# Filler matmuls on the tensor engine during the first entry, and a later start for the second entry's staged sums on GpSimd

A Trainium2 kernel in raw Bass, reviewed for correctness before it was run.

## The reference

~~~python
import numpy as np
import jax
import jax.numpy as jnp
def _softmax(x, axis=-1):
    return jax.nn.softmax(x, axis=axis)
def _gelu(x):
    return jax.nn.gelu(x, approximate=True)
def _silu(x):
    return jax.nn.silu(x)
def _sigmoid(x):
    return jax.nn.sigmoid(x)
def _layernorm(x, axis=-1, eps=1e-05):
    m = jnp.mean(x, axis=axis, keepdims=True)
    v = jnp.var(x, axis=axis, keepdims=True)
    return (x - m) / jnp.sqrt(v + eps)
def _scatter_add(tgt, idx, src, axis=0):
    return tgt.at[idx].add(src)
def _segment_sum(src, seg, n):
    return jax.ops.segment_sum(src, seg, n)
kernel_name = 'mk_flamingo_gated_d1_seqx_r4_1fc376'
def setup_inputs(seed: int=0):
    np.random.seed(seed)
    _w = jnp.asarray
    def _rec_inputs():
        import jax
        import jax.numpy as jnp
        _rk = jax.random.key(seed)
        x = -0.0002928 + 1 * jax.random.normal(jax.random.fold_in(_rk, 1), (16, 128, 1024), jnp.float32)
        _lenS = 128 - jax.random.randint(jax.random.fold_in(_rk, 7), (16,), 0, max(1, 128 // 4) + 1, jnp.int32)
        _lenS2 = 128 - jax.random.randint(jax.random.fold_in(_rk, 8), (16,), 0, max(1, 128 // 4) + 1, jnp.int32)
        _ctx_4096P = jax.random.normal(jax.random.fold_in(_rk, 11), (16, 16, 1024), jnp.float32)
        _ctx_4096c = jax.random.dirichlet(jax.random.fold_in(_rk, 511), 0.3 * jnp.ones((16,), jnp.float32), (16, 128))
        _ctx_4096t = jnp.einsum('bsk,bkd->bsd', _ctx_4096c, _ctx_4096P)
        _ctx_4096t = _ctx_4096t * jax.lax.rsqrt(jnp.mean(jnp.square(_ctx_4096t)) + 1e-12) * 0.953939
        ctx_4096 = -2.8382e-05 + 0.999851 * (_ctx_4096t + 0.3 * jax.random.normal(jax.random.fold_in(_rk, 611), (16, 128, 1024), jnp.float32))
        _validS = jnp.arange(128)[None, :] < _lenS[:, None]
        _validS2 = jnp.arange(128)[None, :] < _lenS2[:, None]
        _causal = jnp.tril(jnp.ones((128, 128), dtype=bool))
        mask_1x1xSxS2_ff0 = jnp.where(jnp.ones((1, 1, 128, 128), dtype=bool), 0.0, -1000000000.0).astype(jnp.float32)
        _g = jax.random.normal(jax.random.fold_in(_rk, 9001), (2, 1), jnp.float32)
        _g = jnp.sign(_g) * jnp.maximum(jnp.abs(_g), 1.0) + (_g == 0) * 1.0
        g_xattn = _g[0]
        g_ffn = _g[1]
        return (x, ctx_4096, mask_1x1xSxS2_ff0, g_xattn, g_ffn)
    x, ctx_4096, mask_1x1xSxS2_ff0, g_xattn, g_ffn = _rec_inputs()
    def _L0_xattn_setup():
        import jax, jax.numpy as jnp
        import numpy as np
        NUM_HEADS = 32
        NUM_KV_HEADS = 8
        HEAD_DIM = 128
        HIDDEN = 1024
        EPS = 1e-05
        def rmsnorm(x, w, eps=EPS):
            xf = x.astype(jnp.float32)
            var = jnp.mean(xf * xf, axis=-1, keepdims=True)
            return w * (xf * jax.lax.rsqrt(var + eps)).astype(x.dtype)
        key = jax.random.key(seed)
        ks = jax.random.split(key, 10)
        B, Q, KV = (1, 256, 1601)
        s = 1.0 / np.sqrt(HIDDEN)
        return {'hidden_states': jax.random.normal(ks[0], (B, Q, HIDDEN), jnp.float32), 'cross_attention_states': jax.random.normal(ks[1], (B, KV, HIDDEN), jnp.float32), 'attention_mask': jnp.zeros((B, 1, Q, KV), jnp.float32), 'q_proj_w': jax.random.normal(ks[2], (NUM_HEADS * HEAD_DIM, HIDDEN), jnp.float32) * s, 'k_proj_w': jax.random.normal(ks[3], (NUM_KV_HEADS * HEAD_DIM, HIDDEN), jnp.float32) * s, 'v_proj_w': jax.random.normal(ks[4], (NUM_KV_HEADS * HEAD_DIM, HIDDEN), jnp.float32) * s, 'o_proj_w': jax.random.normal(ks[5], (HIDDEN, NUM_HEADS * HEAD_DIM), jnp.float32) * s, 'q_norm_w': jnp.ones((HEAD_DIM,), jnp.float32), 'k_norm_w': jnp.ones((HEAD_DIM,), jnp.float32)}
    _L0_xattn_all = _L0_xattn_setup()
    _L0_xattn_in = {k: v for k, v in _L0_xattn_all.items() if k in ('q_proj_w', 'k_proj_w', 'v_proj_w', 'o_proj_w', 'q_norm_w', 'k_norm_w')}
    del _L0_xattn_all
    def _L0_ffn_setup():
        import jax, jax.numpy as jnp
        import numpy as np
        BATCH, SEQ, D = (2, 512, 1024)
        K, TOPK, RANK = (64, 16, 16)
        ALPHA = 32.0
        SCALING = ALPHA / RANK
        key = jax.random.key(seed)
        k1, k2, k3, k4 = jax.random.split(key, 4)
        x = jax.random.normal(k1, (BATCH, SEQ, D), dtype=jnp.float32)
        A = jax.random.normal(k2, (K, RANK, D), dtype=jnp.float32) * 0.02
        B = jax.random.normal(k3, (K, D, RANK), dtype=jnp.float32) * 0.02
        Wr = jax.random.normal(k4, (K, D), dtype=jnp.float32) * 0.02
        return {'x': x, 'A': A, 'B': B, 'Wr': Wr}
    _L0_ffn_all = _L0_ffn_setup()
    _L0_ffn_in = {k: v for k, v in _L0_ffn_all.items() if k in ('A', 'B', 'Wr')}
    del _L0_ffn_all
    return {'x': x, 'ctx_4096': ctx_4096, 'mask_1x1xSxS2_ff0': mask_1x1xSxS2_ff0, 'g_xattn': g_xattn, 'g_ffn': g_ffn, 'L0_xattn_q_proj_w': _L0_xattn_in['q_proj_w'], 'L0_xattn_k_proj_w': _L0_xattn_in['k_proj_w'], 'L0_xattn_v_proj_w': _L0_xattn_in['v_proj_w'], 'L0_xattn_o_proj_w': _L0_xattn_in['o_proj_w'], 'L0_xattn_q_norm_w': _L0_xattn_in['q_norm_w'], 'L0_xattn_k_norm_w': _L0_xattn_in['k_norm_w'], 'L0_ffn_A': _L0_ffn_in['A'], 'L0_ffn_B': _L0_ffn_in['B'], 'L0_ffn_Wr': _L0_ffn_in['Wr']}
def reference(x, ctx_4096, mask_1x1xSxS2_ff0, g_xattn, g_ffn, L0_xattn_q_proj_w, L0_xattn_k_proj_w, L0_xattn_v_proj_w, L0_xattn_o_proj_w, L0_xattn_q_norm_w, L0_xattn_k_norm_w, L0_ffn_A, L0_ffn_B, L0_ffn_Wr):
    import jax
    import jax.numpy as jnp
    def _L0_xattn_ref(hidden_states, cross_attention_states, attention_mask, q_proj_w, k_proj_w, v_proj_w, o_proj_w, q_norm_w, k_norm_w):
        import jax, jax.numpy as jnp
        import numpy as np
        NUM_HEADS = 32
        NUM_KV_HEADS = 8
        HEAD_DIM = 128
        HIDDEN = 1024
        EPS = 1e-05
        def rmsnorm(x, w, eps=EPS):
            xf = x.astype(jnp.float32)
            var = jnp.mean(xf * xf, axis=-1, keepdims=True)
            return w * (xf * jax.lax.rsqrt(var + eps)).astype(x.dtype)
        B, Q, _ = hidden_states.shape
        KV = cross_attention_states.shape[1]
        n_rep = NUM_HEADS // NUM_KV_HEADS
        q = (hidden_states @ q_proj_w.T).reshape(B, Q, NUM_HEADS, HEAD_DIM).transpose(0, 2, 1, 3)
        k = (cross_attention_states @ k_proj_w.T).reshape(B, KV, NUM_KV_HEADS, HEAD_DIM).transpose(0, 2, 1, 3)
        v = (cross_attention_states @ v_proj_w.T).reshape(B, KV, NUM_KV_HEADS, HEAD_DIM).transpose(0, 2, 1, 3)
        q = rmsnorm(q, q_norm_w)
        k = jnp.repeat(k, n_rep, axis=1)
        v = jnp.repeat(v, n_rep, axis=1)
        k = rmsnorm(k, k_norm_w)
        scale = 1.0 / np.sqrt(HEAD_DIM)
        scores = jnp.einsum('bhqd,bhkd->bhqk', q, k) * scale + attention_mask
        attn = jax.nn.softmax(scores.astype(jnp.float32), axis=-1).astype(q.dtype)
        out = jnp.einsum('bhqk,bhkd->bhqd', attn, v)
        out = out.transpose(0, 2, 1, 3).reshape(B, Q, NUM_HEADS * HEAD_DIM)
        return out @ o_proj_w.T
    def _L0_ffn_ref(x, A, B, Wr):
        import jax, jax.numpy as jnp
        import numpy as np
        BATCH, SEQ, D = (2, 512, 1024)
        K, TOPK, RANK = (64, 16, 16)
        ALPHA = 32.0
        SCALING = ALPHA / RANK
        prefix = x.shape[:-1]
        xf = x.reshape(-1, x.shape[-1])
        N = xf.shape[0]
        scores = xf @ Wr.T
        top_vals, top_idx = jax.lax.top_k(scores, TOPK)
        gates = jax.nn.softmax(top_vals, axis=-1)
        G = jnp.zeros((N, K), xf.dtype).at[jnp.arange(N)[:, None], top_idx].set(gates)
        h = jnp.einsum('nd,krd->nkr', xf, A)
        out = jnp.einsum('nkr,kdr->nd', h * G[:, :, None], B)
        return (out * SCALING).reshape(*prefix, -1)
    x = x + jnp.tanh(g_xattn[0]) * _L0_xattn_ref(_layernorm(x, axis=-1), ctx_4096, mask_1x1xSxS2_ff0, L0_xattn_q_proj_w, L0_xattn_k_proj_w, L0_xattn_v_proj_w, L0_xattn_o_proj_w, L0_xattn_q_norm_w, L0_xattn_k_norm_w)
    x = x + jnp.tanh(g_ffn[0]) * _L0_ffn_ref(_layernorm(x, axis=-1), L0_ffn_A, L0_ffn_B, L0_ffn_Wr)
    return x
_drawn_inputs = setup_inputs
def setup_inputs(seed=0):
    import zlib
    import numpy as np
    out = dict(_drawn_inputs(seed))
    spreads = {'L0_xattn_q_norm_w': (1.0, 0.2), 'L0_xattn_k_norm_w': (1.0, 0.2)}
    factors = {'L0_ffn_Wr': 2.851}
    for name, (base, spread) in spreads.items():
        noise = np.random.default_rng([zlib.crc32(name.encode()), seed]).standard_normal(out[name].shape)
        drawn = base * np.exp(spread * noise) if base else spread * noise
        out[name] = jnp.asarray(drawn.astype(out[name].dtype))
    for name, factor in factors.items():
        out[name] = (out[name] * factor).astype(out[name].dtype)
    return out
~~~

## The kernel before

This version passed the check below.

Parts that the change does not touch are left out, as marked.

~~~python
import concourse.bass as bass
from concourse import mybir
from contextlib import ExitStack
FP32 = mybir.dt.float32
FP32R = mybir.dt.float32r
ALU = mybir.AluOpType
ACT = mybir.ActivationFunctionType
AX = mybir.AxisListType
P = 128
S = 128
BATCHES = 16
HIDDEN = 1024
HALF = 512
HEADS, KV_HEADS, HEAD_DIM = 32, 8, 128
EXPERTS, RANK, TOPK = 64, 16, 16
EPS = 1e-5
LOWEST = -3.0e38
PAIRS = 8
SEVEN = (0, 1, 2, 3, 4, 5, 6)
BANK_OF = (0, 1, 2, 3, 0, 2, 3)
KV0, QA0, O0, A0, B0, ENTRIES = 0, 16, 48, 80, 88, 96
class Entry:
# ... lines 23 to 36 left out
TAUS = 10
TOKEN_SETS = (2, 3)
AHEAD_SETS, AHEAD = (5, 6, 7), (0, 1, 2, 3)
LAST_AHEAD_SET = 9
FIRST_AHEAD_SETS = (1, 2)
FILL_POSITIONS = (2, 4, 5, 6, 7, 8, 9)
FILL_POSITIONS_AHEAD = (1, 2, 3, 4, 7, 8, 9)
class Plan:
    def __init__(self):
# ... lines 46 to 52 left out
        for entry in self.entries:
# ... lines 54 to 64 left out
            for k in self.a_order(e):
                fills += 1
                self.fill[e, k] = fills
                self.slot_free[e, k] = last_user.get(k, 0)
            for k in entry.ks:
                products += 1
# ... lines 71 to 88 left out
    def a_order(self, e):
# ... lines 90 to 92 left out
        return SEVEN if entry.ks else ()
    def t_fill(self, t, k):
        return 7 * t + self.t_order[t].index(k) + 1
    def next(self, e):
# ... lines 97 to 130 left out
class Declared:
    def __init__(self, nc, arrays):
        def arg(name):
            return nc.dram_tensor(f"in_{name}", arrays[name].shape, FP32, kind="ExternalInput").ap()
        def scratch(name, *shape):
            return nc.dram_tensor(name, shape, FP32).ap()
# ... lines 137 to 148 left out
        self.y = nc.dram_tensor("out_y", (BATCHES, S, HIDDEN), FP32, kind="ExternalOutput").ap()
# ... lines 150 to 170 left out
def build(nc, d):
    with ExitStack() as ctx:
        program(nc, d, Plan(), [ctx.enter_context(nc.psum_tensor(f"bank{i}", [P, 512], FP32)) for i in range(8)],
                lambda name: ctx.enter_context(nc.semaphore(name)), ctx)
def program(nc, d, plan, bank, sem, ctx):
    m = Sbuf(nc)
    t_hi, t_lo, t_raw = [], [], []
    for k in SEVEN:
        hi, lo, raw = m.pair(f"t{k}", [P, 4, HALF])
        t_hi.append(hi), t_lo.append(lo), t_raw.append(raw)
    s_hi_all, s_lo_all = m.put("s_hi", [P, 7, HALF], FP32R), m.put("s_lo", [P, 7, HALF], FP32R)
    s_hi, s_lo = [s_hi_all[:, k, :] for k in SEVEN], [s_lo_all[:, k, :] for k in SEVEN]
    staged = m.put("staged", [P, 7, HALF])
    ev, usum = m.put("ev", [P, HALF]), m.put("usum", [P, HALF])
# ... lines 185 to 256 left out
    again_in, b12_in = [sem(f"again_in{w}") for w in range(2)], sem("b12_in")
    t_hi_done, t_lo_done, t0_combo = sem("t_hi_done"), sem("t_lo_done"), sem("t0_combo")
    st_in, st12_in = sem("staged_in"), sem("staged12_in")
    s_sum, s_hi_done, s_lo_done = sem("s_sum"), sem("s_hi_done"), sem("s_lo_done")
# ... lines 261 to 288 left out
    CONSTS = 5
    GATE_STEPS = 10
# ... lines 291 to 298 left out
    def tiles_at(beat, table):
        found = []
        for i in range(PAIRS):
            at = beat - plan.beat0[A0 + i + 1]
            found += [(i, t) for t in table.get(at, ())]
        return found
    GATED_AT = {2: (0, 1), 4: (2,), 5: (3,)}
    COLUMNS_AT = {4: (0, 1), 6: (2,), 7: (3,)}
    COPIED_AT = {5: (0, 1), 7: (2,), 8: (3,)}
    OUT_AT = {8: (0,)}
# ... lines 309 to 312 left out
    COMBOS = ((2, 0), (3, 2), (0, 0), (1, 1))
    ADDED = ((2, 2, True), (3, 3, True), (0, 3, False), (1, 0, False))
    def combo_step(e, second):
        if 1 <= e <= 6:
            return None if second else (1, e - 1)
        slots = [(QA0 + n, s) for n in range(1, 30) if n not in (14, 15, 16) for s in (False, True)]
        u = slots.index((e, second)) if (e, second) in slots else 36
        return (2 + u // 6, u % 6) if u < 36 else None
# ... lines 321 to 337 left out
    def ahead_free():
        return max(plan.t_fill(AHEAD_SETS[-1], k) for k in AHEAD)
    def summed_at_turn(e):
        return plan.first_of_set[entries[e].tau] == e and entries[e].tau in (1, 2, 5, 6, 7, 8, 9) or e == B0 + 1
    def pair_of_output(i):
        return 7 - i
    RESULT = ((1, 1), (0, 0), (0, 1), (1, 0))
    @block.sync
    def _(sp):
# ... lines 347 to 367 left out
        def load_first_ahead(tau):
# ... lines 369 to 371 left out
            else:
                sp.wait_ge(t_lo_done, plan.t_fill(1, 0))
                sp.wait_ge(xt_out, 64)
                src = d.xt[0, 0].rearrange("a p c -> p a c")
# ... lines 376 to 379 left out
        def load_ahead(tau, k):
# ... lines 381 to 386 left out
            else:
                sp.wait_ge(t_lo_done, plan.t_fill(tau - 1, k))
            src = weights(tau, k)
            sp.dma_start(ahead[k][:, :, :], src).then_inc(ahead_in[k], 16)
# ... lines 391 to 448 left out
        def group_keys(y, blk):
            if y:
                sp.wait_ge(s_done, 8 * y - 2 if blk else 8 * y)
            else:
                sp.wait_ge(t_lo_done, plan.t_fill(2, 0))
            for w in range(2):
                if y == 0 and blk:
# ... lines 456 to 489 left out
        def router_weights_in():
            sp.wait_ge(t_lo_done, ahead_free())
            sp.dma_start(rw_raw[:, :, :, :], d.w_r).then_inc(rw_in, 16)
        def gated_out(beat):
# ... lines 494 to 496 left out
        def rows2_in(i):
            b = i % 2
            if i == 0:
                sp.wait_ge(t_lo_done, plan.t_fill(LAST_AHEAD_SET, 0))
                sp.wait_ge(f_out[0], 128)
                sp.wait_ge(f_out[1], 128)
# ... lines 503 to 612 left out
        for b in range(2):
            sp.wait_ge(y_out[b], 32 * 4)
    @block.tensor
    def _(pe):
        def part(e, k, at):
            entry, out = entries[e], bank[BANK_OF[k]]
            if at == 0:
                pe.wait_ge(s_lo_done, plan.fill[e, k])
                if plan.first_of_set[entry.tau] == e:
                    pe.wait_ge(t_lo_done, plan.t_fill(entry.tau, k))
                if plan.before[e, k]:
                    pe.wait_ge(taken[BANK_OF[k]], plan.before[e, k])
            w = k
            cols = slice(at * P, at * P + P)
            start = k < 4 and at == 0
            out, high, low = out[:, :], t_hi[k][:, at, :], t_lo[k][:, at, :]
            if entry.tau in TOKEN_SETS:
                out = out.rearrange("p (a c) -> p a c", a=4)
                high = t_hi[k][:, :, at * P:at * P + P]
                low = t_lo[k][:, :, at * P:at * P + P]
            nc.tensor.matmul(out, s_hi[w][:, cols], high, start=start, stop=False, skip_group_check=True)
            nc.tensor.matmul(out, s_hi[w][:, cols], low, start=False, stop=False, skip_group_check=True)
            done = nc.tensor.matmul(out, s_lo[w][:, cols], high, start=False, stop=at == 3, skip_group_check=True)
            if at == 3:
                done.then_inc(prod, 1)
# ... lines 638 to 640 left out
        def key_columns(e, w):
# ... lines 642 to 645 left out
            for g in range(4):
                done = nc.tensor.transpose(bank[4 + w][:, g * P:g * P + P], kn[w][:, g, :], ident[:, :])
            done.then_inc(kt_done, 1)
        def x_columns(t, half):
# ... lines 650 to 656 left out
            elif t % 2:
                pe.wait_ge(xo_act, 3 * u + 2)
            elif u:
                pe.wait_ge(xo_act, 3 * u)
            for i in range(4):
                at = (4 * half + i) * P
                done = nc.tensor.transpose(bank[6 + half][:, i * P:i * P + P], xr[t % 2][:, at:at + P], ident[:, :])
            done.then_inc(xt_done, 1)
        def query_rows(i):
            q, j = i // 4, i % 4
            k = (3, 5, 4, 6)[j]
            pe.wait_ge(taken[BANK_OF[k]], plan.after[QA0 + q, k])
            if i:
                pe.wait_ge(q_squared, i)
            else:
                pe.wait_ge(kt_copied, 32)
            for b in range(4):
                done = nc.tensor.transpose(bank[4][:, b * S:b * S + S], qt[j][:, b, :], ident[:, :])
            done.then_inc(qt_done, 1)
        def scores(i):
            q, j = i // 4, i % 4
            blk = 1 - j // 2
            pe.wait_ge(kg_in[blk], 16 * (q // 2 + 1))
            if i:
                pe.wait_ge(s_masked, i)
            else:
                pe.wait_ge(xo_dve, 16)
            for b in range(4):
                done = nc.tensor.matmul(bank[6][:, b * S:b * S + S], qt[j][:, b, :], kg[blk][:, b, :], start=True, stop=True)
            done.then_inc(s_done, 1)
        def probs_columns(i):
            pe.wait_ge(p_norm, i + 1)
            if i:
                pe.wait_ge(pt_lo_done, i)
            for b in range(4):
                done = nc.tensor.transpose(bank[5][:, b * S:b * S + S], pr[i % 3][:, b, :], ident[:, :])
            done.then_inc(pt_done, 1)
        def weighted_values(w):
            q, r = w // 4, w % 4
            blk, pair = 1 - r // 2, (w // 2) % 2
            pe.wait_ge(pt_lo_done, 4 * q + 2 * (r // 2) + 2)
            pe.wait_ge(v_lo_done, 2 * (q // 2) + (1 if blk else 2))
            if w:
                pe.wait_ge(ot_copied, w)
            else:
                pe.wait_ge(xo_act, 24)
            for i in range(2):
                a, out = 2 * (r % 2) + i, bank[7][:, i * 256:i * 256 + 256].rearrange("p (h q) -> p h q", h=2)
                heads = slice(2 * pair, 2 * pair + 2)
                nc.tensor.matmul(out, v_hi[blk][:, a, :], pt_hi[:, heads, a, :], start=True, stop=False)
                nc.tensor.matmul(out, v_hi[blk][:, a, :], pt_lo[:, heads, a, :], start=False, stop=False)
                done = nc.tensor.matmul(out, v_lo[blk][:, a, :], pt_hi[:, heads, a, :], start=False, stop=True)
            done.then_inc(pv_done, 1)
        def row_columns(i, w):
            pe.wait_ge(f_norm, 2 * i + w + 1)
            if i == PAIRS - 1 and w:
                pe.wait_ge(rt_copied, 1)
                pe.wait_ge(gate_step, 1)
            for half in range(2):
                b, rows = 4 + 2 * w + half, xr2[w]
                if i:
                    pe.wait_ge(fo_act, 4 * i - 3 + 2 * w + half)
                for c in range(4):
                    at = (4 * half + c) * P
                    done = nc.tensor.transpose(bank[b][:, c * P:c * P + P], rows[:, at:at + P], ident[:, :])
                done.then_inc(ft_done, 1)
        def finish(beat):
            for i, at in finishing(beat):
                if at == 5:
                    row_columns(i, 0)
                if at == 7:
                    row_columns(i, 1)
        def router(i):
            out = bank[score_banks(i)[0]][:, 0:2 * S].rearrange("p (b q) -> p b q", b=2)
            pe.wait_ge(s_lo_done, plan.fill[A0 + i, 6])
            if i == 0:
                pe.wait_ge(rw_lo_done, 1)
            if i < 2:
                pe.wait_ge(fo_act, 27 + 2 * i)
            else:
                pe.wait_ge(rt_copied, i)
            for half in range(2):
                for at in range(4):
                    cols = slice(at * P, at * P + P)
                    high, low = (s[:, 4 * half:4 * half + 3:2, cols] for s in (s_hi_all, s_lo_all))
                    nc.tensor.matmul(out, rw_hi[:, half, at, :], high, start=half == 0 and at == 0, stop=False)
                    nc.tensor.matmul(out, rw_hi[:, half, at, :], low, start=False, stop=False)
                    done = nc.tensor.matmul(out, rw_lo[:, half, at, :], high, start=False, stop=half == 1 and at == 3)
            done.then_inc(rt_done, 1)
        def score_rows(i):
            b = score_banks(i)[1]
            pe.wait_ge(rt_copied, i + 1)
            if i < 2:
                pe.wait_ge(fo_act, 28 + 2 * i)
            else:
                pe.wait_ge(gate_step, GATE_STEPS * (i - 1) + 1)
            for w in range(2):
                done = nc.tensor.transpose(bank[b][:, w * P:w * P + P], sct[:, w * S:w * S + S], ident[:, :])
            done.then_inc(st_done, 1)
        def rank_columns(beat):
            for i, t in tiles_at(beat, COLUMNS_AT):
                n = 4 * i + t
                pe.wait_ge(h_gated, n + 1)
                if n < 2:
                    pe.wait_ge(fo_act, 31 + n)
                else:
                    pe.wait_ge(hc_copied, n - 1)
                for c in range(4):
                    done = nc.tensor.transpose(bank[6 + t % 2][:, c * P:c * P + P], ring[4 * (i % 2) + t][:, c * P:c * P + P], ident[:, :])
                done.then_inc(hc_done, 1)
        for e in range(KV0, QA0):
            for j, k in enumerate(entries[e].ks):
                product(e, k)
                if e and j == 0 and e == 1:
                    pe.wait_ge(const_in, 16 * CONSTS)
                if e and j == 2:
                    key_columns(e - 1, 0)
                    x_columns(e - 1, 0)
                if e and j == 3:
                    x_columns(e - 1, 1)
                if e and j == 5:
                    key_columns(e - 1, 1)
        for n in range(34):
            e = QA0 + n
            for r in range(4):
                i = 4 * (n - 1) + r
                if 0 <= i < 128:
                    query_rows(i)
                if n == 0 and r == 2:
                    key_columns(15, 0)
                    x_columns(15, 0)
                    x_columns(15, 1)
                if n == 0 and r == 3:
                    key_columns(15, 1)
                for t in range(7 * r, 7 * r + 7):
                    part(e, t // 4, t % 4)
                    if t % 7 == 2:
                        if 0 <= i < 128:
                            scores(i)
                        if 0 <= i - 2 < 128:
                            probs_columns(i - 2)
                    if t % 7 == 4 and n >= 2:
                        weighted_values(4 * (n - 2) + r)
        for e in range(O0 + 2, A0):
            for j in SEVEN:
                product(e, j)
                finish(plan.beat0[e] + j)
        for e in range(A0, B0):
            for j in SEVEN:
                product(e, j)
                finish(plan.beat0[e] + j)
                rank_columns(plan.beat0[e] + j)
                if j == 3:
                    router(e - A0)
                if j == 4:
                    score_rows(e - A0)
        for e in range(B0, ENTRIES):
            for j in SEVEN:
                product(e, j)
                rank_columns(plan.beat0[e] + j)
    def staged_ready(engine, e, k):
        if k in (0, 6):
            engine.wait_ge(st_in, 16 * (plan.order[e] + 1))
        elif k == 4:
            engine.wait_ge(st12_in, 16 * (plan.order[e] + 1))
        else:
            engine.wait_ge(s_sum, plan.sums[e] - 4 + {2: 1, 1: 2, 3: 3, 5: 4}[k])
    def before_next(e, j):
        order, count = plan.a_order(plan.next(e)) if plan.next(e) else (), len(entries[e].ks)
        first = count - 3 if plan.last_of_set[entries[e].tau] == e else count - 2
        return {first: order[:2], first + 1: order[2:4]}.get(j, ())
    def after_start(e, j):
        if e == 0:
            return ()
        return {0: (4, 5), 1: (6,)}.get(j, ())
    def pool_rounds(e):
        return QA0 < e <= O0 + 2
    SLOT_BEATS = ((0, 1), (2, 3), (4, 5), (6,))
    @block.scalar
    def _(act):
        def fill_t(beat):
            for tau, k in plan.t_due.get(beat, ()):
                if loaded_ahead(tau, k):
                    act.wait_ge(prod, plan.prod[plan.last_of_set[tau - 1], k])
                    if tau in FIRST_AHEAD_SETS:
                        act.wait_ge(first_ahead_in, 16 * tau)
                    elif tau == LAST_AHEAD_SET:
                        act.wait_ge(last_ahead_in, 16)
                    else:
                        act.wait_ge(ahead_in[k], 16 * (AHEAD_SETS.index(tau) + 1))
                    nc.scalar.copy(t_hi[k][:, :, :], ahead_tile(tau, k)[:, :, :]).then_inc(t_hi_done, 1)
                else:
                    act.wait_ge(t_in[k], 16 * t_loads(tau, k))
                    nc.scalar.copy(t_hi[k][:, :, :], t_raw[k][:, :, :]).then_inc(t_hi_done, 1)
        def fill_s(e, ks):
            if e is None or pool_rounds(e):
                return
            if ks and A0 < e <= B0:
                act.wait_ge(rt_done, e - A0)
            for k in ks:
                if plan.slot_free[e, k]:
                    act.wait_ge(prod, plan.slot_free[e, k])
                staged_ready(act, e, k)
                nc.scalar.copy(s_hi[k][:, :], staged[:, k, :]).then_inc(s_hi_done, 1)
        def first_product(e):
            act.wait_ge(prod, plan.prod[e, 0])
            if e:
                act.wait_ge(taken[3], plan.after[e - 1, 3])
                if O0 + 24 <= e - 1 < A0:
                    act.wait_ge(o_sum, parts_added(e - 1 - O0))
            nc.scalar.copy(ev[:, :], bank[0][:, :]).then_inc(taken[0], 1)
        def key_squares(e, w):
            n = 2 * e + w
            act.wait_ge(taken[3 if w else 0], plan.after[e, 6 if w else 4])
            if e:
                act.wait_ge(kt_done, n - 1)
            for g in range(4):
                done = nc.scalar.activation(kn[w][:, g, :], kr[w][:, g, :], ACT.Square, accum_out=k_ss[w][:, g:g + 1])
            done.then_inc(k_squared, 1)
            act.wait_ge(k_squared, n + 1)
            nc.scalar.activation(k_ln[w][:, :], k_ss[w][:, :], ACT.Ln, bias=eps[:, :], scale=1.0 / HEAD_DIM).then_inc(k_logged, 1)
            act.wait_ge(k_logged, n + 1)
            nc.scalar.activation(k_seed[w][:, :], k_ln[w][:, :], ACT.Exp, scale=-0.5).then_inc(k_seeded, 1)
# ... lines 880 to 906 left out
        def query_tile(n):
# ... lines 908 to 910 left out
            else:
                act.wait_ge(t_lo_done, plan.t_fill(2, 0))
            nc.scalar.copy(qt[2][:, :, :], bank[0][:, :].rearrange("p (b q) -> p b q", b=4)).then_inc(taken[0], 1)
        def sums_tile(q):
# ... lines 915 to 961 left out
        def finish(beat):
            for i, at in finishing(beat):
# ... lines 964 to 970 left out
                if at in (6, 8):
                    w = (at - 6) // 2
                    for half in range(2):
# ... lines 974 to 976 left out
                        elif w == 0:
                            act.wait_ge(t_lo_done, ahead_free())
                        block = {(0, 0): 0, (1, 0): 1, (1, 1): 2, (0, 1): 3}[w, half]
                        nc.scalar.copy(xo2[:, block, :], bank[4 + 2 * w + half][:, :]).then_inc(fo_act, 1)
# ... lines 981 to 1008 left out
        def first_t(k):
            if k in (0, 4, 5):
                act.wait_ge(t_in[k], 16)
            else:
                act.wait_ge(t0_combo, {2: 1, 3: 2, 1: 3, 6: 4}[k])
            nc.scalar.copy(t_hi[k][:, :, :], t_raw[k][:, :, :]).then_inc(t_hi_done, 1)
        fill_s(0, (0, 4, 6))
        first_t(0)
# ... lines 1017 to 1114 left out
    def _(dve):
        def low(out, whole, hi):
            return nc.vector.tensor_tensor(out, whole, hi.bitcast(FP32), ALU.subtract)
        def fill_t(beat):
            for tau, k in plan.t_due.get(beat, ()):
                dve.wait_ge(t_hi_done, plan.t_fill(tau, k))
                whole = ahead_tile(tau, k) if loaded_ahead(tau, k) else t_raw[k]
                low(t_lo[k][:, :, :], whole[:, :, :], t_hi[k][:, :, :]).then_inc(t_lo_done, 1)
        def turn_sums(e, j):
            if e + 1 == ENTRIES or j != 4 or not summed_at_turn(e + 1):
# ... lines 1125 to 1134 left out
        def fill_s(e, ks):
            for k in ks:
                dve.wait_ge(s_hi_done, plan.fill[e, k])
                low(s_lo[k][:, :], staged[:, k, :], s_hi[k][:, :]).then_inc(s_lo_done, 1)
        def plus(out, a, k):
            return nc.vector.tensor_tensor(out, a, bank[BANK_OF[k]][:, :], ALU.add).then_inc(taken[BANK_OF[k]], 1)
# ... lines 1141 to 1202 left out
        def query_tile(n, j):
# ... lines 1204 to 1206 left out
            else:
                dve.wait_ge(t_lo_done, plan.t_fill(2, 0))
            (result22 if j == 0 else result12 if j == 1 else result21)(e, flat(qt[j]))
        def sums_tile(q, k):
# ... lines 1211 to 1219 left out
        def softmax_max(i):
# ... lines 1221 to 1231 left out
            dve.wait_ge(s_masked, i + 1)
            nc.vector.tensor_reduce(nmax[w][:, :], pr[i % 3][:, :, :], AX.X, ALU.max, negate=True).then_inc(s_max, 1)
        def softmax_norm(i):
            w = i % 2
# ... lines 1236 to 1266 left out
        def normalise2(f, w):
# ... lines 1268 to 1271 left out
            elif w == 0:
                dve.wait_ge(t_lo_done, ahead_free())
            nc.vector.tensor_scalar(xr2[w][:, :], acc[b][:, 2 * w:2 * w + 2, :].rearrange("p c q -> p (c q)"), x_mv[w][:, 0:1],
                                    x_rstd[w][:, :], ALU.subtract, ALU.mult).then_inc(f_norm, 1)
# ... lines 1276 to 1355 left out
        def first_t(k):
            if k in (1, 3):
                dve.wait_ge(t0_combo, 4 if k == 1 else 3)
            dve.wait_ge(t_hi_done, plan.t_fill(0, k))
            low(t_lo[k][:, :, :], t_raw[k][:, :, :], t_hi[k][:, :, :]).then_inc(t_lo_done, 1)
        fill_s(0, (0, 4, 6))
        first_t(0)
# ... lines 1363 to 1426 left out
                    if n < 32:
                        query_tile(n, 1)
                    else:
                        sums_tile(n - 32, 5)
                if r == 0 and n == 0:
                    fill_s(e, (4, 5, 6))
                    normalise(15)
                if r == 0 and n:
                    fill_s(e, (3, 4, 5, 6))
                if n == 0 and r == 2:
                    columns(15)
                if r == 3:
                    fill_s(plan.next(e), (0, 1, 2))
                if r == 1 and n % 2 == 0 and 2 <= n < 33:
                    values_low(n - 1)
                if 0 <= i < 128:
                    softmax_max(i)
                if 0 <= i - 1 < 128:
                    softmax_norm(i - 1)
                if 0 <= i - 2 < 128:
                    probs_low(i - 2)
                if r == 3 and n % 2 and n < 32:
                    values_low(n - 1)
                for j in SLOT_BEATS[r]:
                    fill_t(plan.beat0[e] + j)
        for q in range(2, 32):
            e = O0 + q
            for j in SEVEN:
                if j == 0:
                    (sums_tile if in_dram(q - 1) else add_sums)(q - 1, 6)
                if j == 1:
                    second_product(e)
                if j == 2:
                    third_product(e)
                if j in (3, 5) and in_dram(q):
                    sums_tile(q, j)
                if j in (3, 4, 5) and not in_dram(q):
                    add_sums(q, j)
                if q > 2:
                    fill_s(e, after_start(e, j))
                elif j == 0:
                    fill_s(e, (3, 4, 5, 6))
                finish(plan.beat0[e] + j)
                turn_sums(e, j)
                fill_s(e + 1, before_next(e, j))
                fill_t(plan.beat0[e] + j)
                if j == 3 and q == 28:
                    router_weights()
        for e in range(A0, B0):
            i = e - A0
            for j in SEVEN:
                if j == 0:
                    if i:
                        rank_tile(i - 1, 3)
                        choose(i - 1, 2)
                    else:
                        add_sums(31, 6)
                if j == 1:
                    second_product(e)
                    if i:
                        choose(i - 1, 3)
                if j == 2:
                    third_product(e)
                if j == 3:
                    rank_tile(i, 0)
                if j == 5:
                    rank_tile(i, 2)
                    choose(i, 0)
                if j == 6:
                    choose(i, 1)
                fill_s(e, after_start(e, j))
                finish(plan.beat0[e] + j)
                turn_sums(e, j)
                fill_s(e + 1, before_next(e, j))
                fill_t(plan.beat0[e] + j)
        for e in range(B0, ENTRIES):
            for j in SEVEN:
                if j == 0:
                    if e == B0:
                        rank_tile(7, 3)
                        choose(7, 2)
                    else:
                        y_rows(e - 1 - B0, 7)
                if j == 1:
                    second_product(e)
                    if e == B0:
                        choose(7, 3)
                if j == 2:
                    third_product(e)
                y_rows(e - B0, j)
                fill_s(e, after_start(e, j))
                turn_sums(e, j)
                fill_s(plan.next(e), before_next(e, j))
                fill_t(plan.beat0[e] + j)
        y_rows(PAIRS - 1, 7)
    @block.gpsimd
    def _(pool):
        def newton(step, after, ss, scale, seed, v, t, out):
            nc.gpsimd.tensor_scalar(v, ss, scale, EPS, ALU.mult, ALU.add).then_inc(step, 1)
            nc.gpsimd.tensor_tensor(t, seed, seed, ALU.mult).then_inc(step, 1)
            pool.wait_ge(step, after - 3)
            nc.gpsimd.tensor_tensor(t, t, v, ALU.mult).then_inc(step, 1)
            pool.wait_ge(step, after - 2)
            nc.gpsimd.tensor_scalar(t, t, -0.5, 1.5, ALU.mult, ALU.add).then_inc(step, 1)
            pool.wait_ge(step, after - 1)
            nc.gpsimd.tensor_tensor(out, t, seed, ALU.mult).then_inc(step, 1)
        def sums(e):
            if e is None or summed_at_turn(e):
                return
            at = plan.sums[e] - 4
            pool.wait_ge(st_in, 16 * (plan.order[e] + 1))
            nc.gpsimd.tensor_tensor(staged[:, 2, :], staged[:, 3, :], staged[:, 6, :], ALU.subtract).then_inc(s_sum, 1)
            pool.wait_ge(s_sum, at + 1)
            nc.gpsimd.tensor_tensor(staged[:, 1, :], staged[:, 2, :], staged[:, 0, :], ALU.subtract).then_inc(s_sum, 1)
            nc.gpsimd.tensor_tensor(staged[:, 3, :], staged[:, 0, :], staged[:, 3, :], ALU.subtract).then_inc(s_sum, 1)
            pool.wait_ge(st12_in, 16 * (plan.order[e] + 1))
            pool.wait_ge(s_sum, at + 2)
            nc.gpsimd.tensor_tensor(staged[:, 5, :], staged[:, 4, :], staged[:, 1, :], ALU.add).then_inc(s_sum, 1)
        def fill_s(e, ks):
            for k in ks:
                pool.wait_ge(prod, plan.slot_free[e, k])
                staged_ready(pool, e, k)
                nc.gpsimd.tensor_copy(s_hi[k][:, :], staged[:, k, :]).then_inc(s_hi_done, 1)
        def combo_add(e, second):
            if combo_step(e, second) and combo_step(e, second)[1] >= 2:
                which, step = combo_step(e, second)
                to, frm, raw = ADDED[step - 2]
                pool.wait_ge(combo_copied[to], 16 * which)
                if not raw:
                    pool.wait_ge(combo_added[frm], 16 * which)
                part = d.sets[which, frm] if raw else d.combos[which, frm]
                nc.gpsimd.dma_start(d.combos[which, to], part, accum_op=ALU.add, max_dma_last_dim=8192).then_inc(combo_added[to], 16)
        def keys(e, w):
            n = 2 * e + w
            pool.wait_ge(k_seeded, n + 1)
            newton(k_step, 5 * (n + 1), k_ss[w][:, :], 1.0 / HEAD_DIM, k_seed[w][:, :], k_v[w][:, :], k_t[w][:, :], k_rstd[w][:, :])
            pool.wait_ge(k_step, 5 * (n + 1))
            if e:
                pool.wait_ge(kt_done, n - 1)
            nc.gpsimd.tensor_tensor(kn[w][:, :, :], kr[w][:, :, :], k_rstd[w][:, :].unsqueeze(2).to_broadcast([P, 4, S]),
                                    ALU.mult).then_inc(k_scaled, 1)
        def rows(t):
            w = t % 2
            pool.wait_ge(x_seeded, t + 1)
            newton(x_step, 5 * (t + 1), x_mv[w][:, 1:2], 1.0, x_seed[w][:, :], x_v[w][:, :], x_t[w][:, :], x_rstd[w][:, :])
        def columns(u):
            pool.wait_ge(xo_dve, 2 * u + 2)
            nc.gpsimd.tensor_tensor(xo[:, 1, :, :], xo[:, 3, :, :], xo[:, 0, :, :], ALU.add).then_inc(xo_pool, 1)
            pool.wait_ge(xo_pool, 2 * u + 1)
            nc.gpsimd.tensor_tensor(xo[:, 6, :, :], xo[:, 4, :, :], xo[:, 1, :, :], ALU.add).then_inc(xo_pool, 1)
        def queries(i):
            w = i % 2
            pool.wait_ge(q_seeded, i + 1)
            newton(q_step, 5 * (i + 1), q_ss[w][:, :], 1.0 / HEAD_DIM, q_seed[w][:, :], q_v[w][:, :], q_t[w][:, :], q_rstd[w][:, :])
        def values_high(n):
            blk = 1 - n % 2
            pool.wait_ge(vg_in[blk], 16 * (n // 2 + 1))
            nc.gpsimd.tensor_copy(v_hi[blk][:, :, :], v_raw[blk][:, :, :]).then_inc(v_hi_done, 1)
        def finish(beat):
            for i, at in finishing(beat):
                if at in (2, 3):
                    w = at - 2
                    n = 2 * i + w
                    pool.wait_ge(f_seeded, n + 1)
                    newton(f_step, 5 * (n + 1), x_mv[w][:, 1:2], 1.0, x_seed[w][:, :], x_v[w][:, :], x_t[w][:, :], x_rstd[w][:, :])
        def add_sums(q, j):
            b, e = q % 2, O0 + q
            if j == 1:
                pool.wait_ge(acc_in[b], 16 * loads_up_to(q))
                pool.wait_ge(taken[1], plan.after[e, 1])
                for at, sign in ((1, ALU.subtract), (2, ALU.add)):
                    nc.gpsimd.tensor_tensor(acc[b][:, at, :], acc[b][:, at, :], usum[:, :], sign).then_inc(o_sum, 1)
            if j == 3:
                pool.wait_ge(taken[3], plan.after[e, 3])
                nc.gpsimd.tensor_tensor(acc[b][:, 3, :], acc[b][:, 3, :], ev[:, :], ALU.add).then_inc(o_sum, 1)
        def sums_out(q):
            b, e = q % 2, O0 + q
            for c, k in ((0, 4), (2, 5), (3, 6)):
                pool.wait_ge(taken[c], plan.after[e, k])
            if q == 0:
                pool.wait_ge(sums_set, 256)
            if q >= 2:
                pool.wait_ge(acc_out[b], 16 * added_before(q))
            nc.gpsimd.dma_start(d.sums[pair_of(q)], acc[b][:, :, :], accum_op=ALU.add, max_dma_last_dim=8192).then_inc(acc_out[b], 16)
        def router_weights():
            pool.wait_ge(rw_in, 16)
            nc.gpsimd.tensor_tensor(rw_raw[:, 1, :, EXPERTS:P], rw_raw[:, 1, :, EXPERTS:P], rw_raw[:, 0, :, EXPERTS:P],
                                    ALU.add).then_inc(rw_sum, 1)
        def gate(beat):
            for i, t in tiles_at(beat, GATED_AT):
                e, w, k = A0 + i, 4 * (i % 2) + t, (3, 4, 5, 6)[t]
                rows, half = RESULT[t]
                pool.wait_ge(taken[BANK_OF[k]], plan.after[e, k])
                pool.wait_ge(gate_step, GATE_STEPS * (i + 1))
                tile = ring[w][:, :].rearrange("p (e r) -> p e r", r=RANK)
                gates = w1[i % 2][:, rows, 32 * half:32 * half + 32].unsqueeze(2).to_broadcast([P, 32, RANK])
                nc.gpsimd.tensor_tensor(tile, tile, gates, ALU.mult).then_inc(h_gated, 1)
        sums(0)
        for e in range(KV0, QA0):
            for j in SEVEN:
                if j == 4:
                    combo_add(e, False)
                if j == 2 and e:
                    keys(e - 1, 1)
                if j == 3:
                    sums(e + 1)
                if j == 5:
                    if e and e % 2 == 0:
                        columns(e // 2 - 1)
                    rows(e)
                if j == 6:
                    keys(e, 0)
        for n in range(34):
            e = QA0 + n
            for r in range(4):
                i = 4 * (n - 1) + r
                if r == 0 and n:
                    fill_s(e, (3, 4, 5, 6))
                if r == 3:
                    fill_s(plan.next(e), (0, 1, 2))
                if n == 0 and r == 1:
# ... lines 1648 to 1692 left out
~~~

## The change

During entry 0 the tensor engine waits while the first weight set is loaded, combined and split, and its clock can drop. The change issues five throwaway matmuls before product 2 and ten before product 1 of that entry, reading operands already on chip and writing to idle bank 7, so the array stays warm. It also holds GpSimd's sums for entry 1 until the low part of weight tile 5 exists, which keeps GpSimd off the SBUF port it shares with VectorE while VectorE prepares the first weights.

~~~diff
--- before.py
+++ after.py
@@ -763,10 +763,15 @@
                     pe.wait_ge(hc_copied, n - 1)
                 for c in range(4):
                     done = nc.tensor.transpose(bank[6 + t % 2][:, c * P:c * P + P], ring[4 * (i % 2) + t][:, c * P:c * P + P], ident[:, :])
                 done.then_inc(hc_done, 1)
+        def spare_products(n):
+            for _ in range(n):
+                nc.tensor.matmul(bank[7][:, :], s_hi[0][:, 0:P], t_hi[0][:, 0, :], start=True, stop=True)
         for e in range(KV0, QA0):
             for j, k in enumerate(entries[e].ks):
+                if e == 0:
+                    spare_products({2: 5, 1: 10}.get(k, 0))
                 product(e, k)
                 if e and j == 0 and e == 1:
                     pe.wait_ge(const_in, 16 * CONSTS)
                 if e and j == 2:
@@ -1533,8 +1538,10 @@
         def sums(e):
             if e is None or summed_at_turn(e):
                 return
             at = plan.sums[e] - 4
+            if e == 1:
+                pool.wait_ge(t_lo_done, plan.t_fill(0, 5))
             pool.wait_ge(st_in, 16 * (plan.order[e] + 1))
             nc.gpsimd.tensor_tensor(staged[:, 2, :], staged[:, 3, :], staged[:, 6, :], ALU.subtract).then_inc(s_sum, 1)
             pool.wait_ge(s_sum, at + 1)
             nc.gpsimd.tensor_tensor(staged[:, 1, :], staged[:, 2, :], staged[:, 0, :], ALU.subtract).then_inc(s_sum, 1)
~~~

## The check

The check is the build for the chip, then a run in the instruction-level simulator with its race detector on. The run must end, and the outputs must be finite and agree with the reference within bounds. The ways it can end:

A. it passes
B. a data race: two accesses to the same memory (SBUF, PSUM or DRAM) that nothing orders, a PSUM bank conflict among them
C. a semaphore race: a wait that different increments can meet, or an increment or clear that is not ordered with a wait and can change what the wait sees
D. deadlock or hang: instructions wait on each other for ever, whether the build finds the cycle, the simulator stops, or the run times out
E. NaN or inf turns up in an output or on the way
F. wrong values: finite, but they differ from the reference by more than the check allows
G. a read of memory that was never written or still holds another tile's data, or an access out of bounds
H. the build refuses the kernel: no space, an operand or instruction that the hardware rules do not allow, or a check of the builder such as low-precision accumulation
I. the chip stops the program with an error

## The review, before the run

**Bank 7.** The filler writes `bank[7][:, :]` with `start=True, stop=True`. In the code shown, the next user is `x_columns(e - 1, 1)` from entry 1 on. That is also PE work, and its readers wait for `xt_done`. No other engine touches bank 7 during entry 0, and the later transposes overwrite what the filler left. `weighted_values` comes much later. Safe.

**Shapes and dtypes.** `s_hi[0][:, 0:P]` is 128x128 FP32R and `t_hi[0][:, 0, :]` is 128x512 in the same form that `part` uses. The output is exactly one 2 KiB bank. Safe.

**Read after write.** If product 0 leads entry 0, as `fill_s(0, (0, 4, 6))` and `first_t(0)` suggest, PE has already passed `s_lo_done` and `t_lo_done` for slot 0. Both follow the matching high copies. The filler reads finite, written data.

**Reuse of `t_hi[0]`.** ACT's refill waits for `plan.prod[plan.last_of_set[tau - 1], k]`. That is the product of tile 0 in the last entry of set 0. If that entry is later than entry 0, its product follows the filler in PE order. Safe.

**Reuse of `s_hi[0]`.** This place deserves the least trust.
- Before the change the last reader of slot 0 in entry 0 was `product(0, 0)`. `plan.slot_free[1, 0]` records that product, so its value is 1 if product 0 comes first.
- ACT's `fill_s(1, ...)` does `act.wait_ge(prod, plan.slot_free[e, k])`, then `staged_ready`, then `nc.scalar.copy(s_hi[k][:, :], staged[:, k, :])`.
- The filler before products 2 and 1 reads `s_hi[0]` after `prod` has already become 1. The filler increments nothing, and `slot_free` does not know about it.
- `before_next(0, j)` requests slots (0, 1) at j = 5, and slot 0 is filled first. The wait for product 1 that belongs to slot 1 therefore comes too late to help.

**Other edges that could order the refill after the filler.**
- `st_in` for slot 0 of entry 1 should depend on the staged buffer being consumed, which is ACT, DVE and Pool work. It gives no evident PE edge.
- The new Pool wait delays `s_sum`, but `staged_ready` for k = 0 uses only `st_in`, so slot 0 is unaffected.
- `first_product(0)` waits only for `plan.prod[0, 0]`.
- ACT's handling of the bank 0 result may wait for product 4. That would help only if product 4 comes after product 1 in entry 0.
- Entry 0 appears to be ordered by availability. Products 0 and 4 use raw operands on both sides, while 2 and 1 need the combinations counted by `t0_combo`. An order such as 0, 4, 2, 1, ... makes product 4's signal precede both fillers, and nothing remains to order the ACT write.
- The hidden part of ACT's entry 0 loop could still contain a later PE wait. That is the main reason for doubt.

The filler's result is never used, so a changed `s_hi[0]` would not alter the outputs. A race detector would still report the unordered read and write.

**The GpSimd wait.** Only DVE increments `t_lo_done`, in program order, so the wait has one meaning. Pool has only `sums(0)` ahead of it. DVE's `first_t(5)` needs ACT's high copy and the weight load, and neither should need `sums(1)`. A cycle would need `first_t(5)` to sit behind `fill_s(1, (0, 1))` on ACT or DVE, which is unlikely because product 5 belongs to entry 0.

**Counts.** `prod`, `taken`, `s_hi_done` and `t_lo_done` keep their totals, because the fillers signal nothing.

**Numerics.** No product bank or operand is written by the change.

Chances: A 40%, B 50%, C 1%, D 5%, E 1%, F 1%, G 1%, H 1%, I 0%.

Forecast: B.

## The result

The version failed with a data race.

~~~text
RaceCondition: Single-core race (core 0)
WRITE(s_hi_70) without proper synchronization with prior op READ(s_hi_70) which is PE instruction #63, but this WRITE is only synchronized with PE instructions through #24.
Prior Instruction I-1616 :  PE Matmult out=[dt.float32@bank7_set:[[512, 128], [1, 512]]] in=[dt.float32r@t0_hi_49_set:[[2048, 128], [1, 512]], dt.float32r@s_hi_70_set:[[3584, 128], [1, 128]]] start_tensor_calc=True stop_tensor_calc=True tile_size=(128, 128) tile_position=(0, 0) 
Current Instruction I-15501 : ACT TensorCopy wait:S[staged_in]>=32 out=[dt.float32r@s_hi_70_set:[[3584, 128], [1, 512]]] in=[dt.float32@staged_72_set:[[3584, 128], [1, 512]]]  update:S[s_hi_done]++1
~~~

## The repair

A later version passed the same check. Against the failing version:

~~~diff
--- before.py
+++ after.py
@@ -759,24 +759,25 @@
                 pe.wait_ge(h_gated, n + 1)
                 if n < 2:
                     pe.wait_ge(fo_act, 31 + n)
                 else:
                     pe.wait_ge(hc_copied, n - 1)
                 for c in range(4):
                     done = nc.tensor.transpose(bank[6 + t % 2][:, c * P:c * P + P], ring[4 * (i % 2) + t][:, c * P:c * P + P], ident[:, :])
                 done.then_inc(hc_done, 1)
         def spare_products(n):
+            pe.wait_ge(s_lo_done, plan.fill[0, 6])
             for _ in range(n):
-                nc.tensor.matmul(bank[7][:, :], s_hi[0][:, 0:P], t_hi[0][:, 0, :], start=True, stop=True)
+                nc.tensor.matmul(bank[7][:, :], s_hi[6][:, 0:P], t_hi[0][:, 0, :], start=True, stop=True)
         for e in range(KV0, QA0):
             for j, k in enumerate(entries[e].ks):
-                if e == 0:
-                    spare_products({2: 5, 1: 10}.get(k, 0))
+                if e == 0 and k in (1, 2):
+                    spare_products(10 if k == 1 else 5)
                 product(e, k)
                 if e and j == 0 and e == 1:
                     pe.wait_ge(const_in, 16 * CONSTS)
                 if e and j == 2:
                     key_columns(e - 1, 0)
                     x_columns(e - 1, 0)
                 if e and j == 3:
                     x_columns(e - 1, 1)
                 if e and j == 5:
~~~

## Why

**The fault.** The filler line reads a buffer whose release was computed without it:

`nc.tensor.matmul(bank[7][:, :], s_hi[0][:, 0:P], t_hi[0][:, 0, :], start=True, stop=True)`

Slot 0 of `s_hi` is refilled for entry 1 by ACT's `fill_s`. That function waits `act.wait_ge(prod, plan.slot_free[e, k])`, then `staged_ready`, then runs `nc.scalar.copy(s_hi[k][:, :], staged[:, k, :]).then_inc(s_hi_done, 1)`. `Plan` sets `slot_free` from `last_user`, which is built from products. The fillers are not products and carry no `then_inc`, so `slot_free` does not count them and they raise no semaphore themselves. A wait can cover them by counting a PE instruction that completes after them.

**How the message arises.** The write waits `S[staged_in]>=32`. In `staged_ready`, slots 0 and 6 wait for `16 * (plan.order[e] + 1)`, so 32 means `plan.order[e]` is 1, which fits entry 1. The tool's two operands must overlap and the filler reads slot 0, so this is the refill of slot 0.

The counting below takes matmuls only, starting at 1. `part` issues three matmuls, so a product has 4 × 3 = 12.
- "Through #24" is then the end of the second product. ACT's waits, direct and inherited, reach no further.
- #63 equals 4 × 12 + 5 + 10. If four products and the group of five precede it, #63 is the last of the ten fillers before product 1.

The fillers thus come after the last PE instruction known to ACT, and nothing orders their reads before the copy. Before the change the last entry 0 reader of slot 0 was `product(0, 0)`. That product lies within #24 on this count, so the earlier version passed.

**The repair.** Reading `s_hi[6]` instead of `s_hi[0]` removes the race. Slot 6 is refilled later if `a_order` gives `SEVEN` for entry 1, which the left-out lines do not confirm: `before_next` names slots from `order[:2]` and `order[2:4]`, while `after_start` has `1: (6,)` and returns nothing for entry 0. The refill also waits for product 6 of entry 0 through `slot_free`. `first_t` ties tile 6 to the fourth `t0_combo`, after tiles 2 and 1, so product 6 plausibly follows both filler groups. Its `prod` increment would then cover them in PE order. On that reading the repair leans on a real ordering that already existed, and it cures the race instead of merely silencing the check.

`pe.wait_ge(s_lo_done, plan.fill[0, 6])` is the other half. The fillers now read slot 6 ahead of the wait in `part` for product 6. DVE writes the low part only after `s_hi_done` reaches the same fill, so this wait shows that the high part exists.

The changed call, `if e == 0 and k in (1, 2):`, does not bear on the race. It keeps the new wait away from the other products of entry 0, where `n` would be 0. The GpSimd wait in `sums`, added with the fillers, is untouched by the repair and has no part in the fault.

**Not settled.** The printed code does not show the order of products in entry 0. It does not show which ACT wait reached #24, nor whether product 6 follows both filler groups or a later wait such as `first_product(1)` orders the slot 6 refill after them. The passing run shows only that some edge suffices.

## On a chip

On a chip the copy could overwrite `s_hi[0]` while a filler streams it, since the Trainium skill's "Trainium Architecture — The Big Picture" says engines run in parallel and unsynchronised access to the same memory is a real hazard. By the code, only the discarded contents of bank 7 would change, and the transposes in `x_columns` overwrite that bank before it is read, so no output should differ. Nothing shown says that such an SBUF overlap raises an error by itself.

## The review in hindsight

The review was right in letter and in cause. The deciding step was: "The filler increments nothing, and `slot_free` does not know about it." It then checked `st_in`, the new Pool wait and `first_product(0)` and found no edge that covers the fillers. It also foresaw that ACT might wait for a second product's signal, which fits the tool's "through #24".

Its example order "0, 4, 2, 1, ..." does not match the count. #63 = 48 + 15 points to four products before the last filler. The order was offered only as an example, and the conclusion does not depend on it.

The 40% left for a pass rested on ACT lines that are not printed, which is a fair reason for doubt. The remark that changed filler results would not alter the outputs also stands.

## What to carry to other kernels

An added instruction whose result is thrown away still reads its operands. When filler or warm-up work is inserted, find the next writer of each operand and check that its waits, direct or inherited, cover the completion of the last filler, for instance by counting a later matmul on the same engine. A release table built from the real consumers does not know of an extra reader. One way is to choose an operand whose next writer waits for a later real consumer on the same engine, and to wait until that operand has been written. Another is to give the extra reader a signal of its own and make the next writer wait for it. In each case check the edge for every operand the filler reads and for the memory it writes.
